# A change to a kernel

A Trainium2 kernel in raw Bass. Each change is traced through the code before it is run; then its result is given, and at the end why.

## The inputs

From the reference program:

~~~python
kernel_name = 'mk_conv_seq_d1_conv_nchw256_r2_2ba782'
_drawn_inputs = setup_inputs
def setup_inputs(seed: int=0):
    np.random.seed(seed)
    _w = jnp.asarray
    def _rec_inputs():
        import jax
        import jax.numpy as jnp
        _gk = jax.random.key(seed)
        x = -0.0002928 + 1 * jax.random.normal(jax.random.fold_in(_gk, 1), (4, 128, 32, 32), jnp.float32)
        return x
    x = _rec_inputs()
    def _L0_conv_setup():
        import jax, jax.numpy as jnp
        import numpy as np
        GN_GROUPS = 8
        GN_EPS = 1e-05
        def _group_norm(x, w, b):
            B, C, H, W = x.shape
            g = x.reshape(B, GN_GROUPS, C // GN_GROUPS, H * W)
            mean = g.mean(axis=(2, 3), keepdims=True)
            var = g.var(axis=(2, 3), keepdims=True)
            g = (g - mean) * jax.lax.rsqrt(var + GN_EPS)
            h = g.reshape(B, C, H * W)
            return h * w[None, :, None] + b[None, :, None]
        key = jax.random.key(seed)
        ks = jax.random.split(key, 11)
        B, C, H, W = (4, 128, 32, 32)
        s = 1.0 / np.sqrt(C)
        inp = {'x': jax.random.normal(ks[0], (B, C, H, W), dtype=jnp.float32), 'gn_w': jnp.ones((C,), jnp.float32), 'gn_b': jnp.zeros((C,), jnp.float32), 'qw': jax.random.normal(ks[1], (C, C), jnp.float32) * s, 'qb': jnp.zeros((C,), jnp.float32), 'kw': jax.random.normal(ks[2], (C, C), jnp.float32) * s, 'kb': jnp.zeros((C,), jnp.float32), 'vw': jax.random.normal(ks[3], (C, C), jnp.float32) * s, 'vb': jnp.zeros((C,), jnp.float32), 'pw': jax.random.normal(ks[4], (C, C), jnp.float32) * s, 'pb': jnp.zeros((C,), jnp.float32)}
        return inp
    _L0_conv_all = _L0_conv_setup()
    _L0_conv_in = {k: v for k, v in _L0_conv_all.items() if k in ('gn_w', 'gn_b', 'qw', 'qb', 'kw', 'kb', 'vw', 'vb', 'pw', 'pb')}
    del _L0_conv_all
    return {'x': x, 'L0_conv_gn_w': _L0_conv_in['gn_w'], 'L0_conv_gn_b': _L0_conv_in['gn_b'], 'L0_conv_qw': _L0_conv_in['qw'], 'L0_conv_qb': _L0_conv_in['qb'], 'L0_conv_kw': _L0_conv_in['kw'], 'L0_conv_kb': _L0_conv_in['kb'], 'L0_conv_vw': _L0_conv_in['vw'], 'L0_conv_vb': _L0_conv_in['vb'], 'L0_conv_pw': _L0_conv_in['pw'], 'L0_conv_pb': _L0_conv_in['pb']}
def setup_inputs(seed=0):
    import zlib
    import numpy as np
    out = dict(_drawn_inputs(seed))
    spreads = {'L0_conv_gn_w': (1.0, 0.2),
     'L0_conv_gn_b': (0.0, 0.1),
     'L0_conv_qb': (0.0, 0.734),
     'L0_conv_kb': (0.0, 0.8),
     'L0_conv_vb': (0.0, 0.1),
     'L0_conv_pb': (0.0, 0.1)}
    factors = {}
    for name, (base, spread) in spreads.items():
        noise = np.random.default_rng([zlib.crc32(name.encode()), seed]).standard_normal(out[name].shape)
        drawn = base * np.exp(spread * noise) if base else spread * noise
        out[name] = jnp.asarray(drawn.astype(out[name].dtype))
    for name, factor in factors.items():
        out[name] = (out[name] * factor).astype(out[name].dtype)
    return out
~~~

## The kernel

This version passes the check below. Lines that stand in the diff are not repeated here, as marked.

~~~python
from contextlib import ExitStack
import concourse.bass as bass
from concourse import mybir
from concourse.alu_op_type import AluOpType as ALU
F32 = mybir.dt.float32
F32R = mybir.dt.float32r
ACT = mybir.ActivationFunctionType
AX = mybir.AxisListType
P = 128
Q = 32
NQ = P // Q
GROUPS = 8
EPS = 1e-5
# ... lines 14 to 22 stand in the diff
    CQ = CH * Q
# ... lines 24 to 35 stand in the diff
        def psum(name, shape):
            return ctx.enter_context(nc.psum_tensor(name, shape, F32))
# ... lines 38 to 45 stand in the diff
        out_bias = sb("out_bias", [P, 1])
        ident = sb("ident", [P, P])
        group_mean = sb("group_mean", [P, P])
        minus_half = sb("minus_half", [P, 1])
# ... lines 50 to 56 stand in the diff
        gmean = sb("gmean", [P, 1])
        dmean = sb("dmean", [P, 1])
        cvar = sb("cvar", [P, 1])
        gvar = sb("gvar", [P, 1])
        rstd = sb("rstd", [P, 1])
        gscale = sb("gscale", [P, 1])
        gms = sb("gms", [P, 1])
        gshift = sb("gshift", [P, 1])
        h = sb("h", [P, 2, N])
        h_hi = sb("h_hi", [P, N], F32R)
        h_lo = sb("h_lo", [P, N], F32R)
        qk_hi = sb("qk_hi", [P, 2, N], F32R)
        qk_lo = sb("qk_lo", [P, 2, N], F32R)
        v_hi = sb("v_hi", [P, 2, KT, P], F32R)
        v_lo = sb("v_lo", [P, 2, KT, P], F32R)
        negmax = sb("negmax", [P, CH])
# ... lines 73 to 99 stand in the diff
        scores_psum, negmax_ready, probs_ready, blocks_ready = map(sem, ("scores_psum", "negmax_ready", "probs_ready", "blocks_ready"))
        moved = [sem(f"moved{a}") for a in range(NQ)]
# ... lines 102 to 119 stand in the diff
                            sp.wait_ge(p_hi_ready, CH * (b - 1) + 2 * (a + 1))
# ... lines 121 to 153 stand in the diff
                for f in range(HALVES):
                    cs = slice(BANK * f, BANK * (f + 1))
                    pe.matmul(S[:, 1, cs], wqk_lo[:, 0, :], h_hi[:, cs], start=True, stop=False)
                    pe.matmul(S[:, 1, cs], wqk_hi[:, 0, :], h_hi[:, cs], start=False, stop=False)
                    pe.matmul(S[:, 1, cs], wqk_hi[:, 0, :], h_lo[:, cs], start=False, stop=True).then_inc(q_psum, 1)
# ... lines 159 to 166 stand in the diff
                    pe.wait_ge(q_hi_ready, 2 * (b + 1))
# ... lines 168 to 173 stand in the diff
                    pe.matmul(S[:, c % 2, ks], qk_hi[:, 0, qs], qk_hi[:, 1, ks], start=True, stop=False)
                    pe.matmul(S[:, c % 2, ks], qk_hi[:, 0, qs], qk_lo[:, 1, ks], start=False, stop=False)
                for f in range(HALVES):
                    ks = slice(BANK * f, BANK * (f + 1))
                    last = pe.matmul(S[:, c % 2, ks], qk_lo[:, 0, qs], qk_hi[:, 1, ks], start=False, stop=True)
                last.then_inc(scores_psum, 1)
            def value_part(m):
                b, n = m // CH, m % CH
                a, half = n // 2, n % 2
                if n == 0:
                    pe.wait_ge(v_hi_ready, VP * (b + 1))
                    pe.wait_ge(v_lo_ready, VP * (b + 1))
                if n % 4 == 0 and b > 0:
                    pe.wait_ge(normed_ready, 2 * (b - 1) + n // 4 + 1)
                pe.wait_ge(p_hi_ready, m + 1)
                pe.wait_ge(p_lo_ready, m + 1)
                for u in range(PT):
                    t = PT * half + u
                    pe.matmul(ACC[:, a, :], v_hi[:, b % 2, t, :], p_hi[:, m % RING, u, :], start=(t == 0), stop=False)
                    pe.matmul(ACC[:, a, :], v_hi[:, b % 2, t, :], p_lo[:, m % RING, u, :], start=False, stop=False)
                    last = pe.matmul(ACC[:, a, :], v_lo[:, b % 2, t, :], p_hi[:, m % RING, u, :],
                                     start=False, stop=(t == KT - 1))
                last.then_inc(part_done, 1)
            def broadcast_rden(k):
                b, g = k // 2, k % 2
# ... lines 199 to 273 stand in the diff
                    cs = slice(BANK * f, BANK * (f + 1))
                    act.activation(qk_hi[:, 0, cs], S[:, 1, cs], ACT.Identity, bias=qb_scaled[:, :]).then_inc(q_hi_ready, 1)
# ... lines 276 to 282 stand in the diff
                act.activation(probs[:, c % 2, :], S[:, c % 2, :], ACT.Exp, bias=negmax[:, i:i + 1],
                               accum_out=den[:, i:i + 1]).then_inc(probs_ready, 1)
            def split_probs(m):
                b, n = m // CH, m % CH
                a, half = n // 2, n % 2
                if half == 0:
                    act.wait_ge(moved[a], MOVED * (b + 1))
                if m >= RING:
                    act.wait_ge(part_done, m - RING + 1)
                    act.wait_ge(p_lo_ready, m - RING + 1)
# ... lines 293 to 342 stand in the diff
                    dve.wait_ge(gmean_psum, b)
                    dve.wait_ge(cvar_ready, b)
                dve.bn_aggr(chan[:, :], bn[:, :, :].rearrange("p a b -> p (a b)")).then_inc(chan_ready, 1)
            def channel_vars(b):
# ... lines 347 to 353 stand in the diff
                dve.scalar_tensor_tensor(cvar[:, :], dmean[:, :], dmean[:, 0:1], chan[:, 1:2], ALU.mult, ALU.add)\
# ... lines 355 to 376 stand in the diff
                    cs = slice(BANK * f, BANK * (f + 1))
                    dve.scalar_tensor_tensor(qk_lo[:, 0, cs], S[:, 1, cs], qb_scaled[:, :], qk_hi[:, 0, cs].bitcast(F32),
                                             ALU.add, ALU.subtract).then_inc(q_lo_ready, 1)
            def row_max(c):
                i = c % CH
                dve.wait_ge(scores_psum, c + 1)
                dve.tensor_reduce(negmax[:, i:i + 1], S[:, c % 2, :], AX.X, ALU.max, negate=True)\
                   .then_inc(negmax_ready, 1)
            def transpose_blocks(c):
                b, i = c // CH, c % CH
                dve.wait_ge(probs_ready, c + 1)
# ... lines 388 to 399 stand in the diff
                dve.wait_ge(part_done, CH * b + 4 * (half + 1))
                dve.wait_ge(bc_ready, 2 * (b + 1))
                if b > 0:
                    dve.wait_ge(out_ready, 2 * (b - 1) + half + 1)
                a = slice(2 * half, 2 * half + 2)
                dve.tensor_tensor(normed[:, half, :].rearrange("p (c a q) -> p c a q", c=CH, a=2),
                                  ACC[:, a, :].rearrange("p a (c q) -> p c a q", c=CH),
                                  rden_bc[:, :].rearrange("p (c a q) -> p c a q", c=CH, a=NQ)[:, :, a, :], ALU.mult)\
                   .then_inc(normed_ready, 1)
# ... lines 409 to 475 stand in the diff
                pool.wait_ge(p_hi_ready, m + 1)
                pool.tensor_tensor(p_lo[:, m % RING], pT[:, a, PT * half:PT * (half + 1), :],
                                   p_hi[:, m % RING].bitcast(F32), ALU.subtract).then_inc(p_lo_ready, 1)
            def add_residual(b, half):
                pool.wait_ge(normed_ready, 2 * b + half + 1)
                pool.wait_ge(resid_ready, b + 1)
                xs = x_sb[:, b, :].rearrange("p (c h r) -> p c h r", c=CH, h=2)[:, :, half, :]
                pool.tensor_tensor(xs, normed[:, half, :].rearrange("p (c r) -> p c r", c=CH), xs, ALU.add)\
                    .then_inc(out_ready, 1)
            pool.memset(ident[:, :], 0.0).then_inc(gm_ready, 1)
            pool.wait_ge(gm_ready, 1)
            pool.affine_select(out=ident[:, :], in_=ident[:, :], compare_op=ALU.not_equal, fill=1.0, base=0,
                               pattern=[[-1, P]], channel_multiplier=1).then_inc(ident_ready, 1)
            gm = group_mean[:, :].rearrange("p (g c) -> p g c", g=GROUPS)
            pool.memset(group_mean[:, :], 1.0 / CPG).then_inc(gm_ready, 1)
            pool.wait_ge(gm_ready, 2)
            pool.affine_select(out=gm, in_=gm, compare_op=ALU.is_ge, fill=0.0, base=0,
                               pattern=[[-CPG, GROUPS], [0, CPG]], channel_multiplier=1).then_inc(ident_ready, 1)
            pool.wait_ge(ident_ready, 2)
# ... lines 495 to 514 stand in the diff
    import concourse.bacc as bacc
    from concourse.bass_utils import run_bass_kernel_spmd
# ... lines 517 to 525 stand in the diff
    ins = {n: nc.dram_tensor(n, a.shape, mybir.dt.from_np(a.dtype), kind="ExternalInput").ap()
           for n, a in arrays.items()}
    out = nc.dram_tensor("out", arrays["x"].shape, F32, kind="ExternalOutput").ap()
    build(nc, **ins, out=out)
    got = run_bass_kernel_spmd(nc, [arrays], core_ids=[0])
    return got.results[0]["out"].reshape(B, C, H, W)
~~~

## The check

Each version is built for the chip and then run in the instruction-level simulator with its race detector on. The run must end, and the outputs must be finite and agree with the reference within bounds. A version can fail by a data race, a semaphore race, a deadlock, NaN or inf, wrong values, a read of memory that it has not written, or a refusal by the build. The simulator fills memory that was never written with NaN and refuses most reads of bytes that still belong to an earlier tile. The race detector takes semaphore waits and drains, with what follows from them, as order. Queue order serves between TensorE's matmuls and transposes, except in the row-tile case below; on another engine it does not order a compute instruction's write after an earlier compute instruction's read, whatever the distance. It also counts as data races, when nothing orders them, two engines on one PSUM bank and 32-partition quadrant, reads included; two matmuls from different row tiles of one tiling mode into one bank and quadrant; and two Pool instructions in which different Q7 cores both read or both write the same 16 partitions, the cores being counted from each operand's start partition. A wait on an engine's compute instruction covers its earlier compute instructions. Most reads of SBUF or PSUM bytes last written under another tensor's name are refused, padding included.

## Change 1, to the kernel above

~~~diff
--- before.py
+++ after.py
@@ -14,9 +14,11 @@
 BANK = 512
 LAG = 12
 AHEAD = 2
-V_STEP = LAG - 10
+V_STEP = LAG - 9
 RING = 3
-def build(nc, x, gn_w, gn_b, qw, qb, kw, kb, vw, vb, pw, pb, out):
+TAIL_SPLIT = (1, 1, 2, 1, 1, 1, 1)
+TAIL_MULTIPLIED = (1, 2, 1, 2, 2)
+def build(nc, x, vectors, weights, out):
     B, C, N = x.shape
     CH = N // P
     KT = CH
@@ -24,12 +26,16 @@
     HALVES = N // BANK
     PT = KT // 2
     GC = BANK // P
-    VP = 4
+    VP = 2
     VT = KT // VP
     SCALE = float(C) ** -0.5
     CPG = C // GROUPS
     STEPS = B * CH
-    assert C == P and HALVES == 2 and 2 * NQ == CH and 2 * CQ == BANK and CQ * PT == N
+    L = B - 1
+    PAIRS = CH // 2
+    PN = 2 * P
+    DIRECT = CH * L
+    assert B > 2 and B % 2 == 0 and C == P and HALVES == 2 and 2 * NQ == CH and 2 * CQ == BANK and CQ * PT == N
     with ExitStack() as ctx:
         def sb(name, shape, dt=F32):
             return ctx.enter_context(nc.sbuf_tensor(name, shape, dt))
@@ -38,8 +44,8 @@
         def sem(name):
             return ctx.enter_context(nc.semaphore(name))
         x_sb = sb("x_sb", [P, B, N])
-        w_nat = sb("w_nat", [P, 4, P])
-        rows = sb("rows", [6, P])
+        w_in = sb("w_in", [P, 4, P])
+        QW, KW, PW, VW = range(4)
         cols = sb("cols", [P, 6])
         GNW, GNB, QB, KB, VB, PB = range(6)
         qb_scaled = sb("qb_scaled", [P, 1])
@@ -50,7 +56,6 @@
         warm = sb("warm", [P, 1])
         wqk_hi = sb("wqk_hi", [P, 2, P], F32R)
         wqk_lo = sb("wqk_lo", [P, 2, P], F32R)
-        pwT = sb("pwT", [P, P])
         wpv = sb("wpv", [P, P])
         bn = sb("bn", [P, HALVES, 6])
         chan = sb("chan", [P, 2])
@@ -73,27 +78,33 @@
         den = sb("den", [P, CH])
         rden = sb("rden", [P, 2, CH])
         probs = sb("probs", [P, 2, N])
-        blocks = sb("blocks", [P, 2, NQ, KT, CH, Q])
         pT = sb("pT", [P, NQ, KT, CQ])
         p_hi = sb("p_hi", [P, RING, PT, CQ], F32R)
         p_lo = sb("p_lo", [P, RING, PT, CQ], F32R)
         rden_bc = sb("rden_bc", [P, N])
         normed = sb("normed", [P, 2, BANK])
+        vL_hi, vL_lo = (v[:, :].rearrange("p (t c) -> p t c", t=KT) for v in (h_hi, h_lo))
+        rdenL_bc = h[:, (L + 1) % 2, :]
+        blocks = [sb("blocks0", [P, NQ, KT, CH, Q]), None]
+        with nc.sbuf_tensor("blocks1", [P, NQ, KT, CH, Q], F32) as blocks1:
+            blocks[1] = blocks1
+        pair_hi = sb("pair_hi", [P, 2, KT, 2, P], F32R)
+        pair_lo = sb("pair_lo", [P, 2, KT, 2, P], F32R)
         S = psum("S", [P, 2, N])
         ACC = psum("ACC", [P, NQ, CQ])
         BC = psum("BC", [P, BANK])
         VT_PS = psum("VT_PS", [P, BANK])
-        w_psum = [S[:, n // 2, BANK * (n % 2):BANK * (n % 2) + P] for n in range(4)]
-        x0_loaded, xs_loaded, w_loaded, rows_loaded = map(sem, ("x0_loaded", "xs_loaded", "w_loaded", "rows_loaded"))
+        pair_out = [VT_PS[:, 0:PN], VT_PS[:, PN:2 * PN], VT_PS[:, 0:PN], ACC[:, 0, :]]
+        x0_loaded = [sem(f"x0_loaded{f}") for f in range(HALVES)]
+        xs_loaded, w_loaded, cols_loaded = map(sem, ("xs_loaded", "w_loaded", "cols_loaded"))
         ident_ready, gm_ready, half_ready = map(sem, ("ident_ready", "gm_ready", "half_ready"))
-        cols_psum, cols_ready, qbs_ready = map(sem, ("cols_psum", "cols_ready", "qbs_ready"))
-        wT_psum, wqk_hi_ready, wqk_lo_ready = map(sem, ("wT_psum", "wqk_hi_ready", "wqk_lo_ready"))
-        pwT_ready, wpv_psum, wpv_ready = map(sem, ("pwT_ready", "wpv_psum", "wpv_ready"))
-        bias_psum, bias_ready = map(sem, ("bias_psum", "bias_ready"))
+        qbs_ready, wqk_hi_ready, wqk_lo_ready = map(sem, ("qbs_ready", "wqk_hi_ready", "wqk_lo_ready"))
+        pv_psum, wpv_ready, bias_ready = map(sem, ("pv_psum", "wpv_ready", "bias_ready"))
         bn_ready, chan_ready, gmean_psum, gmean_ready = map(sem, ("bn_ready", "chan_ready", "gmean_psum", "gmean_ready"))
         dmean_ready, cvar_ready, gvar_psum, gvar_ready = map(sem, ("dmean_ready", "cvar_ready", "gvar_psum", "gvar_ready"))
         rstd_ready, gscale_ready, gms_ready, gshift_ready = map(sem, ("rstd_ready", "gscale_ready", "gms_ready", "gshift_ready"))
-        h_ready, h_hi_ready, h_lo_ready, resid_ready = map(sem, ("h_ready", "h_hi_ready", "h_lo_ready", "resid_ready"))
+        h_ready, h_hi_ready, h_lo_ready = map(sem, ("h_ready", "h_hi_ready", "h_lo_ready"))
+        resid_ready = sem("resid_ready")
         k_psum, k_hi_ready, k_lo_ready = map(sem, ("k_psum", "k_hi_ready", "k_lo_ready"))
         q_psum, q_hi_ready, q_lo_ready = map(sem, ("q_psum", "q_hi_ready", "q_lo_ready"))
         v_psum, v_hi_ready, v_lo_ready = map(sem, ("v_psum", "v_hi_ready", "v_lo_ready"))
@@ -102,18 +113,30 @@
         MOVED = 16 * NQ
         p_hi_ready, p_lo_ready, part_done = map(sem, ("p_hi_ready", "p_lo_ready", "part_done"))
         rden_ready, bc_psum, bc_ready = map(sem, ("rden_ready", "bc_psum", "bc_ready"))
+        pT_psum, pair_hi_ready, pair_lo_ready, pair_done = map(sem, ("pT_psum", "pair_hi_ready", "pair_lo_ready", "pair_done"))
+        pair_normed, pair_out_ready = map(sem, ("pair_normed", "pair_out_ready"))
         normed_ready, out_ready, stored = map(sem, ("normed_ready", "out_ready", "stored"))
+        def parts_of(c, lag, tail):
+            t = c - CH * (L - 1) - lag
+            if t < 0:
+                return range(max(c - lag, 0), max(c - lag + 1, 0))
+            first = CH * (L - 1) + sum(tail[:t])
+            return range(first, first + sum(tail[t:t + 1]))
+        def parts_split(c):
+            return parts_of(c, LAG - AHEAD, TAIL_SPLIT)
+        def parts_multiplied(c):
+            return parts_of(c, LAG, TAIL_MULTIPLIED)
         block = ctx.enter_context(nc.Block())
         @block.sync
         def _(sp):
-            sp.dma_start(x_sb[:, 0, :], x[0]).then_inc(x0_loaded, 16)
-            for n, v in enumerate((gn_w, gn_b, qb, kb, vb, pb)):
-                sp.dma_start(rows[n:n + 1, :], v.rearrange("(a c) -> a c", a=1)).then_inc(rows_loaded, 16)
-            for n, w in enumerate((qw, kw, vw, pw)):
-                sp.dma_start(w_nat[:, n, :], w).then_inc(w_loaded, 16)
+            for f in range(HALVES):
+                cs = slice(BANK * f, BANK * (f + 1))
+                sp.dma_start(x_sb[:, 0, cs], x[0, :, cs]).then_inc(x0_loaded[f], 16)
+            sp.dma_start(cols[:, :], vectors).then_inc(cols_loaded, 16)
+            sp.dma_start(w_in[:, :, :], weights.rearrange("n a b -> a n b")).then_inc(w_loaded, 16)
             sp.dma_start(x_sb[:, 1:B, :], x[1:B].rearrange("b c n -> c b n")).then_inc(xs_loaded, 16)
-            for b in range(B + 1):
-                if b < B:
+            for b in range(B):
+                if b < L:
                     sp.wait_ge(blocks_ready, CH * (b + 1))
                     for a in range(NQ):
                         if b > 0:
@@ -121,33 +144,38 @@
                             sp.wait_ge(p_lo_ready, CH * (b - 1) + 2 * (a + 1))
                         for j in range(NQ):
                             sp.dma_start(pT[Q * j:Q * (j + 1), a].rearrange("p t n -> p (t n)"),
-                                         blocks[Q * a:Q * (a + 1), b % 2, j].rearrange("p t c q -> p (t c q)"))\
+                                         blocks[b % 2][Q * a:Q * (a + 1), j].rearrange("p t c q -> p (t c q)"))\
                               .then_inc(moved[a], 16)
-                if b > 0:
+                if 0 < b < L:
                     sp.wait_ge(out_ready, 2 * b)
                     sp.dma_start(out[b - 1], x_sb[:, b - 1, :]).then_inc(stored, 16)
-            sp.wait_ge(stored, 16 * B)
+            sp.wait_ge(pair_out_ready, 2)
+            sp.dma_start(out[L, :, 0:BANK], x_sb[:, L, 0:BANK]).then_inc(stored, 16)
+            sp.wait_ge(out_ready, 2 * L)
+            sp.dma_start(out[L - 1], x_sb[:, L - 1, :]).then_inc(stored, 16)
+            for r in range(PAIRS // 2, PAIRS):
+                sp.wait_ge(pair_out_ready, r + 1)
+                cs = slice(PN * r, PN * (r + 1))
+                sp.dma_start(out[L, :, cs], x_sb[:, L, cs]).then_inc(stored, 16)
+            sp.wait_ge(stored, 16 * (B + PAIRS // 2))
         @block.tensor
         def _(pe):
             def group_means(b):
                 pe.wait_ge(chan_ready, b + 1)
-                pe.matmul(BC[:, 0:1], group_mean[:, :], chan[:, 0:1], start=True, stop=True).then_inc(gmean_psum, 1)
+                pe.matmul(VT_PS[:, 0:1], group_mean[:, :], chan[:, 0:1], start=True, stop=True).then_inc(gmean_psum, 1)
             def group_vars(b):
                 pe.wait_ge(cvar_ready, b + 1)
-                pe.matmul(BC[:, 2:3], group_mean[:, :], cvar[:, :], start=True, stop=True).then_inc(gvar_psum, 1)
+                pe.matmul(VT_PS[:, 2:3], group_mean[:, :], cvar[:, :], start=True, stop=True).then_inc(gvar_psum, 1)
             def project_k(b):
                 if b > 0:
                     pe.wait_ge(probs_ready, CH * b - 1)
-                pe.wait_ge(h_hi_ready, b + 1)
-                for f in range(HALVES):
+                for f in range(HALVES):
+                    pe.wait_ge(h_hi_ready, HALVES * b + f + 1)
+                    pe.wait_ge(h_lo_ready, HALVES * b + f + 1)
                     cs = slice(BANK * f, BANK * (f + 1))
                     pe.matmul(S[:, 0, cs], wqk_hi[:, 1, :], h_hi[:, cs], start=True, stop=False)
                     pe.matmul(S[:, 0, cs], wqk_lo[:, 1, :], h_hi[:, cs], start=False, stop=False)
-                pe.wait_ge(h_lo_ready, b + 1)
-                for f in range(HALVES):
-                    cs = slice(BANK * f, BANK * (f + 1))
-                    last = pe.matmul(S[:, 0, cs], wqk_hi[:, 1, :], h_lo[:, cs], start=False, stop=True)
-                last.then_inc(k_psum, 1)
+                    pe.matmul(S[:, 0, cs], wqk_hi[:, 1, :], h_lo[:, cs], start=False, stop=True).then_inc(k_psum, 1)
             def project_q(b):
                 if b > 0:
                     pe.wait_ge(probs_ready, CH * b)
@@ -159,8 +187,8 @@
             def scores(c):
                 b, i = c // CH, c % CH
                 if i == 0:
-                    pe.wait_ge(k_hi_ready, b + 1)
-                    pe.wait_ge(k_lo_ready, b + 1)
+                    pe.wait_ge(k_hi_ready, HALVES * (b + 1))
+                    pe.wait_ge(k_lo_ready, HALVES * (b + 1))
                     pe.wait_ge(q_hi_ready, 2 * b + 1)
                     pe.wait_ge(q_lo_ready, 2 * b + 1)
                 if i == 1:
@@ -168,6 +196,9 @@
                     pe.wait_ge(q_lo_ready, 2 * (b + 1))
                 if c >= 2:
                     pe.wait_ge(probs_ready, c - 1)
+                if c >= DIRECT + 2:
+                    pe.wait_ge(pair_hi_ready, 2 * (c - 1 - DIRECT))
+                    pe.wait_ge(pair_lo_ready, 2 * (c - 1 - DIRECT))
                 qs = slice(P * i, P * (i + 1))
                 for f in range(HALVES):
                     ks = slice(BANK * f, BANK * (f + 1))
@@ -199,75 +230,110 @@
                 pe.wait_ge(rden_ready, k + 1)
                 if k > 0:
                     pe.wait_ge(bc_ready, k)
-                pe.wait_ge(gvar_ready, min(b + 3, B))
+                else:
+                    pe.wait_ge(bias_ready, 1)
+                    pe.wait_ge(wpv_ready, 1)
                 for c in range(GC):
                     col = rden[:, b % 2, GC * g + c:GC * g + c + 1]
                     last = pe.transpose(BC[:, P * c:P * (c + 1)], col.to_broadcast([P, P]), ident[:, :])
                 last.then_inc(bc_psum, 1)
+            def transpose_probs(c):
+                pe.wait_ge(probs_ready, c + 1)
+                for t in range(KT):
+                    last = pe.transpose(S[:, c % 2, P * t:P * (t + 1)], probs[:, c % 2, P * t:P * (t + 1)], ident[:, :])
+                    if t % (KT // 2) == KT // 2 - 1:
+                        last.then_inc(pT_psum, 1)
+            def value_pair(r, half):
+                if half == 0:
+                    pe.wait_ge(v_hi_ready, VP * B)
+                    pe.wait_ge(v_lo_ready, VP * B)
+                    pe.wait_ge(pair_hi_ready, 4 * (r + 1))
+                    pe.wait_ge(pair_lo_ready, 4 * (r + 1))
+                    if r == 2:
+                        pe.wait_ge(pair_normed, 2)
+                    if r == 3:
+                        pe.wait_ge(normed_ready, 2 * L - 1)
+                for t in range(PT * half, PT * (half + 1)):
+                    hi, lo = (p[:, r % 2, t].rearrange("p d q -> p (d q)") for p in (pair_hi, pair_lo))
+                    pe.matmul(pair_out[r], vL_hi[:, t, :], hi, start=(t == 0), stop=False)
+                    pe.matmul(pair_out[r], vL_hi[:, t, :], lo, start=False, stop=False)
+                    last = pe.matmul(pair_out[r], vL_lo[:, t, :], hi, start=False, stop=(t == KT - 1))
+                if half == 1:
+                    last.then_inc(pair_done, 1)
             def value_tiles(b, p):
                 if b + p > 0:
                     pe.wait_ge(v_hi_ready, VP * b + p)
                     pe.wait_ge(v_lo_ready, VP * b + p)
+                pe.wait_ge(gvar_ready, min(b + 2, B))
                 for u in range(VT):
                     t = VT * p + u
                     last = pe.matmul(VT_PS[:, P * u:P * (u + 1)], h[:, b % 2, P * t:P * (t + 1)], wpv[:, :],
                                      start=True, stop=True)
                 last.then_inc(v_psum, 1)
-            pe.wait_ge(ident_ready, 1)
-            pe.wait_ge(rows_loaded, 16 * 6)
-            pe.transpose(VT_PS[:, 0:6], rows[:, :], ident[0:6, 0:6]).then_inc(cols_psum, 1)
-            pe.wait_ge(w_loaded, 16 * 4)
-            for n, w in enumerate((0, 1, 3)):
-                pe.transpose(w_psum[n], w_nat[:, w, :], ident[:, :]).then_inc(wT_psum, 1)
             pe.wait_ge(gm_ready, 3)
             group_means(0)
             group_vars(0)
-            pe.wait_ge(pwT_ready, 1)
-            pe.matmul(w_psum[3], w_nat[:, 2, :], pwT[:, :], start=True, stop=True).then_inc(wpv_psum, 1)
-            pe.wait_ge(cols_ready, 1)
-            pe.wait_ge(gvar_ready, 1)
-            pe.matmul(BC[:, 0:1], pwT[:, :], cols[:, VB:VB + 1], start=True, stop=True).then_inc(bias_psum, 1)
+            pe.wait_ge(w_loaded, 16)
+            pe.matmul(BC[:, 0:P], w_in[:, VW, :], w_in[:, PW, :], start=True, stop=True)
+            pe.wait_ge(cols_loaded, 16)
+            pe.matmul(BC[:, P:P + 1], w_in[:, PW, :], cols[:, VB:VB + 1], start=True, stop=True).then_inc(pv_psum, 1)
             pe.wait_ge(wqk_hi_ready, 2)
             pe.wait_ge(wqk_lo_ready, 2)
-            pe.wait_ge(wpv_ready, 1)
             project_k(0)
             project_q(0)
-            for c in range(STEPS + LAG):
+            pe.wait_ge(ident_ready, 1)
+            for c in range(STEPS + 2):
                 b, i = c // CH, c % CH
-                if 0 < b < B and i == 0:
-                    project_q(b)
-                if i == 0 and c >= LAG:
-                    value_part(c - LAG)
+                if i == 0 and b < B:
+                    for m in parts_multiplied(c):
+                        value_part(m)
                 if c < STEPS:
                     scores(c)
-                if b < B - 1 and i == CH - 1:
+                if c > DIRECT and c <= STEPS:
+                    transpose_probs(c - 1)
+                if i != 0 or b == B:
+                    for m in parts_multiplied(c):
+                        value_part(m)
+                if c >= DIRECT + 3:
+                    value_pair((c - DIRECT - 3) // 2, (c - DIRECT - 3) % 2)
+                if b < L and i == CH - 1:
                     project_k(b + 1)
-                if i != 0 and c >= LAG:
-                    value_part(c - LAG)
-                if c >= CH and i in (LAG - CH + 1, LAG - CH + 2):
-                    broadcast_rden(2 * (b - 1) + i - (LAG - CH + 1))
-                if b < B - 1 and i == 1:
+                    project_q(b + 1)
+                if 0 < b < B and i in (1, 2):
+                    broadcast_rden(2 * (b - 1) + i - 1)
+                if c == DIRECT + GC + 1 or c == STEPS:
+                    broadcast_rden(2 * L + (c - DIRECT) // CH)
+                if b < L and i == 1:
+                    if b > 0:
+                        pe.wait_ge(v_hi_ready, VP * b)
+                        pe.wait_ge(v_lo_ready, VP * b)
+                    group_means(b + 1)
+                if b < L and i == 2:
+                    group_vars(b + 1)
+                if b < L and 0 <= i - V_STEP < VP:
                     if b == 0:
-                        pe.wait_ge(bias_ready, 1)
-                    else:
-                        pe.wait_ge(bc_ready, 2 * (b - 1))
-                    group_means(b + 1)
-                if b < B - 1 and i == 3:
-                    group_vars(b + 1)
-                if b < B and 0 <= i - V_STEP < VP:
+                        pe.wait_ge(wpv_ready, 1)
                     value_tiles(b, i - V_STEP)
+                if b == L and i < VP:
+                    value_tiles(L, i)
+            value_pair(PAIRS - 1, 1)
         @block.scalar
         def _(act):
-            def split_h(b):
-                act.wait_ge(h_ready, b + 1)
-                if b > 0:
-                    act.wait_ge(q_psum, 2 * b)
-                act.copy(h_hi[:, :], h[:, b % 2, :]).then_inc(h_hi_ready, 1)
+            def normalize_hi(b, f0, f1):
+                act.wait_ge(gshift_ready, b + 1)
+                if b > 0:
+                    act.wait_ge(q_psum, HALVES * b)
+                cs = slice(BANK * f0, BANK * f1)
+                act.activation(h_hi[:, cs], x_sb[:, b, cs], ACT.Identity, bias=gshift[:, :], scale=gscale[:, :])\
+                   .then_inc(h_hi_ready, f1 - f0)
             def add_k_bias(b):
-                act.wait_ge(k_psum, b + 1)
                 if b > 0:
                     act.wait_ge(scores_psum, CH * b)
-                act.activation(qk_hi[:, 1, :], S[:, 0, :], ACT.Identity, bias=cols[:, KB:KB + 1]).then_inc(k_hi_ready, 1)
+                for f in range(HALVES):
+                    act.wait_ge(k_psum, HALVES * b + f + 1)
+                    cs = slice(BANK * f, BANK * (f + 1))
+                    act.activation(qk_hi[:, 1, cs], S[:, 0, cs], ACT.Identity, bias=cols[:, KB:KB + 1])\
+                       .then_inc(k_hi_ready, 1)
             def add_q_bias(b):
                 for f in range(HALVES):
                     act.wait_ge(q_psum, 2 * b + f + 1)
@@ -276,7 +342,9 @@
             def exponentials(c):
                 i = c % CH
                 act.wait_ge(negmax_ready, c + 1)
-                if c >= 2:
+                if c >= DIRECT + 2:
+                    act.wait_ge(pT_psum, 2 * (c - 1 - DIRECT))
+                elif c >= 2:
                     act.wait_ge(blocks_ready, c - 1)
                 if c >= CH and i % GC == 0:
                     act.wait_ge(rden_ready, 2 * (c // CH - 1) + i // GC + 1)
@@ -293,50 +361,80 @@
                 act.copy(p_hi[:, m % RING], pT[:, a, PT * half:PT * (half + 1), :]).then_inc(p_hi_ready, 1)
             def split_v(b, p):
                 act.wait_ge(v_psum, VP * b + p + 1)
+                if b == L:
+                    act.copy(vL_hi[:, VT * p:VT * (p + 1), :],
+                             VT_PS[:, :].rearrange("p (t c) -> p t c", t=VT)).then_inc(v_hi_ready, 1)
+                    return
                 if b > 1:
-                    act.wait_ge(part_done, CH * (b - 1) - 1 + p // 2)
+                    act.wait_ge(part_done, CH * (b - 1) - 1 + p)
                 act.copy(v_hi[:, b % 2, VT * p:VT * (p + 1), :],
                          VT_PS[:, 0:VT * P].rearrange("p (t c) -> p t c", t=VT)).then_inc(v_hi_ready, 1)
+            def split_pairs(c):
+                r, d = (c - DIRECT) // 2, c % 2
+                for f in range(2):
+                    act.wait_ge(pT_psum, 2 * (c - DIRECT) + f + 1)
+                    if c == DIRECT and f == 0:
+                        for a in range(NQ):
+                            act.wait_ge(moved[a], MOVED * (L - 1))
+                    if r > 1:
+                        act.wait_ge(pair_done, r - 1)
+                        act.wait_ge(pair_lo_ready, 4 * (r - 1))
+                    ts = slice(PT * f, PT * (f + 1))
+                    act.copy(pair_hi[:, r % 2, ts, d, :], S[:, c % 2, BANK * f:BANK * (f + 1)]
+                             .rearrange("p (t q) -> p t q", t=PT)).then_inc(pair_hi_ready, 1)
             act.wait_ge(half_ready, 1)
             act.activation(warm[:, :], minus_half[:, :], ACT.Exp)
-            act.wait_ge(wT_psum, 1)
-            act.mul(wqk_hi[:, 0, :], w_psum[0], SCALE).then_inc(wqk_hi_ready, 1)
-            act.wait_ge(wT_psum, 2)
-            act.copy(wqk_hi[:, 1, :], w_psum[1]).then_inc(wqk_hi_ready, 1)
-            act.wait_ge(wT_psum, 3)
-            act.copy(pwT[:, :], w_psum[2]).then_inc(pwT_ready, 1)
-            split_h(0)
+            act.wait_ge(w_loaded, 16)
+            act.mul(wqk_hi[:, 0, :], w_in[:, QW, :], SCALE).then_inc(wqk_hi_ready, 1)
+            act.copy(wqk_hi[:, 1, :], w_in[:, KW, :]).then_inc(wqk_hi_ready, 1)
+            for f in range(HALVES):
+                normalize_hi(0, f, f + 1)
             act.wait_ge(qbs_ready, 1)
             add_k_bias(0)
             add_q_bias(0)
-            for c in range(STEPS + LAG):
+            for c in range(STEPS + 1):
                 b, i = c // CH, c % CH
                 if 0 < b < B and i == 0:
                     add_k_bias(b)
                     add_q_bias(b)
-                if 0 <= c + AHEAD - LAG < STEPS:
-                    split_probs(c + AHEAD - LAG)
+                if c > DIRECT:
+                    split_pairs(c - 1)
+                ahead = parts_split(c)
+                for m in list(ahead)[:1]:
+                    split_probs(m)
                 if c < STEPS:
                     exponentials(c)
+                for m in list(ahead)[1:]:
+                    split_probs(m)
                 if b < B and i == 1:
                     act.wait_ge(bias_ready, 1)
-                    act.wait_ge(h_ready, b + 1)
+                    act.wait_ge(h_ready, HALVES * (b + 1))
+                    act.wait_ge(h_hi_ready, HALVES * (b + 1))
                     act.activation(x_sb[:, b, :], x_sb[:, b, :], ACT.Identity, bias=out_bias[:, :])\
                        .then_inc(resid_ready, 1)
-                if b < B and 0 <= i - V_STEP < VP:
+                if b < L and 0 <= i - V_STEP < VP:
                     split_v(b, i - V_STEP)
-                if c >= CH and i in (LAG - CH + 1, LAG - CH + 2):
-                    g = i - (LAG - CH + 1)
+                if b == L and i < VP:
+                    split_v(b, i)
+                if 0 < b < B and i in (1, 2):
+                    g = i - 1
                     act.wait_ge(bc_psum, 2 * (b - 1) + g + 1)
                     if b > 1:
                         act.wait_ge(normed_ready, 2 * (b - 1))
                     act.copy(rden_bc[:, BANK * g:BANK * (g + 1)], BC[:, :]).then_inc(bc_ready, 1)
-                if b < B - 1 and i == CH - 2:
-                    split_h(b + 1)
+                if c == DIRECT + GC + 1 or c == STEPS:
+                    g = (c - DIRECT) // CH
+                    act.wait_ge(bc_psum, 2 * L + g + 1)
+                    act.wait_ge(v_psum, VP * L)
+                    act.copy(rdenL_bc[:, BANK * g:BANK * (g + 1)], BC[:, :]).then_inc(bc_ready, 1)
+                if b < L and i == CH - 3:
+                    normalize_hi(b + 1, 0, HALVES)
         @block.vector
         def _(dve):
             def channel_stats(b):
                 for f in range(HALVES):
+                    if b == 0:
+                        dve.wait_ge(x0_loaded[f], 16)
                     dve.bn_stats(bn[:, f, :], x_sb[:, b, BANK * f:BANK * (f + 1)]).then_inc(bn_ready, 1)
                 dve.wait_ge(bn_ready, HALVES * (b + 1))
                 if b > 0:
@@ -347,7 +445,7 @@
                 dve.wait_ge(gmean_psum, b + 1)
                 if b > 0:
                     dve.wait_ge(gms_ready, b)
-                dve.tensor_copy(gmean[:, :], BC[:, 0:1]).then_inc(gmean_ready, 1)
+                dve.tensor_copy(gmean[:, :], VT_PS[:, 0:1]).then_inc(gmean_ready, 1)
                 dve.wait_ge(gmean_ready, b + 1)
                 dve.tensor_tensor(dmean[:, :], chan[:, 0:1], gmean[:, :], ALU.subtract).then_inc(dmean_ready, 1)
                 dve.wait_ge(dmean_ready, b + 1)
@@ -355,22 +453,25 @@
                    .then_inc(cvar_ready, 1)
             def group_var(b):
                 dve.wait_ge(gvar_psum, b + 1)
-                dve.tensor_scalar(gvar[:, :], BC[:, 2:3], EPS, None, ALU.add).then_inc(gvar_ready, 1)
+                dve.tensor_scalar(gvar[:, :], VT_PS[:, 2:3], EPS, None, ALU.add).then_inc(gvar_ready, 1)
             def shift(b):
                 dve.wait_ge(gscale_ready, b + 1)
                 dve.tensor_tensor(gms[:, :], gmean[:, :], gscale[:, :], ALU.mult).then_inc(gms_ready, 1)
                 dve.wait_ge(gms_ready, b + 1)
                 dve.tensor_tensor(gshift[:, :], cols[:, GNB:GNB + 1], gms[:, :], ALU.subtract).then_inc(gshift_ready, 1)
-            def normalize(b):
+            def normalize(b, f0, f1):
                 dve.wait_ge(gshift_ready, b + 1)
                 if b > 0:
                     dve.wait_ge(v_psum, VP * b)
-                dve.tensor_scalar(h[:, b % 2, :], x_sb[:, b, :], gscale[:, :], gshift[:, :], ALU.mult, ALU.add)\
-                   .then_inc(h_ready, 1)
+                cs = slice(BANK * f0, BANK * f1)
+                dve.tensor_scalar(h[:, b % 2, cs], x_sb[:, b, cs], gscale[:, :], gshift[:, :], ALU.mult, ALU.add)\
+                   .then_inc(h_ready, f1 - f0)
             def split_k(b):
-                dve.wait_ge(k_hi_ready, b + 1)
-                dve.scalar_tensor_tensor(qk_lo[:, 1, :], S[:, 0, :], cols[:, KB:KB + 1], qk_hi[:, 1, :].bitcast(F32),
-                                         ALU.add, ALU.subtract).then_inc(k_lo_ready, 1)
+                for f in range(HALVES):
+                    dve.wait_ge(k_hi_ready, HALVES * b + f + 1)
+                    cs = slice(BANK * f, BANK * (f + 1))
+                    dve.scalar_tensor_tensor(qk_lo[:, 1, cs], S[:, 0, cs], cols[:, KB:KB + 1], qk_hi[:, 1, cs].bitcast(F32),
+                                             ALU.add, ALU.subtract).then_inc(k_lo_ready, 1)
             def split_q(b):
                 for f in range(HALVES):
                     dve.wait_ge(q_hi_ready, 2 * b + f + 1)
@@ -388,12 +489,15 @@
                 if i == 0 and b > 1:
                     for a in range(NQ):
                         dve.wait_ge(moved[a], MOVED * (b - 1))
-                dve.transpose(blocks[:, b % 2, :, :, i, :].rearrange("p j t q -> p t j q"),
+                dve.transpose(blocks[b % 2][:, :, :, i, :].rearrange("p j t q -> p t j q"),
                               probs[:, c % 2, :].rearrange("p (t j q) -> p t j q", t=KT, j=NQ)).then_inc(blocks_ready, 1)
+            def invert_denominators(c):
+                b, i = c // CH, c % CH
                 if i % GC == GC - 1:
                     g = i // GC
                     if b > 1:
                         dve.wait_ge(bc_psum, 2 * (b - 2) + g + 1)
+                    dve.wait_ge(probs_ready, c + 1)
                     dve.reciprocal(rden[:, b % 2, GC * g:GC * (g + 1)], den[:, GC * g:GC * (g + 1)])\
                        .then_inc(rden_ready, 1)
             def divide(b, half):
@@ -409,67 +513,105 @@
             def split_v(b, p):
                 dve.wait_ge(v_hi_ready, VP * b + p + 1)
                 ts = slice(VT * p, VT * (p + 1))
-                dve.tensor_tensor(v_lo[:, b % 2, ts, :], VT_PS[:, 0:VT * P].rearrange("p (t c) -> p t c", t=VT),
-                                  v_hi[:, b % 2, ts, :].bitcast(F32), ALU.subtract).then_inc(v_lo_ready, 1)
+                hi, lo = (vL_hi, vL_lo) if b == L else (v_hi[:, b % 2], v_lo[:, b % 2])
+                dve.tensor_tensor(lo[:, ts, :], VT_PS[:, :].rearrange("p (t c) -> p t c", t=VT),
+                                  hi[:, ts, :].bitcast(F32), ALU.subtract).then_inc(v_lo_ready, 1)
+            def split_pairs(c):
+                r, d = (c - DIRECT) // 2, c % 2
+                for f in range(2):
+                    dve.wait_ge(pair_hi_ready, 2 * (c - DIRECT) + f + 1)
+                    if r > 1:
+                        dve.wait_ge(pair_done, r - 1)
+                    ts = slice(PT * f, PT * (f + 1))
+                    dve.tensor_tensor(pair_lo[:, r % 2, ts, d, :], S[:, c % 2, BANK * f:BANK * (f + 1)]
+                                      .rearrange("p (t q) -> p t q", t=PT),
+                                      pair_hi[:, r % 2, ts, d, :].bitcast(F32), ALU.subtract).then_inc(pair_lo_ready, 1)
+            def finish_pair(r):
+                dve.wait_ge(bc_ready, 2 * L + r // 2 + 1)
+                dve.wait_ge(pair_done, r + 1)
+                cs = slice(PN * r, PN * (r + 1))
+                dve.tensor_tensor(rdenL_bc[:, cs], pair_out[r], rdenL_bc[:, cs], ALU.mult).then_inc(pair_normed, 1)
+                dve.wait_ge(pair_normed, r + 1)
+                dve.wait_ge(resid_ready, B)
+                dve.tensor_tensor(x_sb[:, L, cs], rdenL_bc[:, cs], x_sb[:, L, cs], ALU.add).then_inc(pair_out_ready, 1)
             dve.memset(minus_half[:, :], -0.5).then_inc(half_ready, 1)
-            dve.wait_ge(x0_loaded, 16)
             channel_stats(0)
-            dve.wait_ge(cols_psum, 1)
-            dve.tensor_copy(cols[:, :], VT_PS[:, 0:6]).then_inc(cols_ready, 1)
-            dve.wait_ge(cols_ready, 1)
+            dve.wait_ge(cols_loaded, 16)
             dve.tensor_scalar(qb_scaled[:, :], cols[:, QB:QB + 1], SCALE, None, ALU.mult).then_inc(qbs_ready, 1)
             channel_vars(0)
             group_var(0)
-            for w, scale in ((0, SCALE), (1, 1.0)):
+            for w, scale in ((QW, SCALE), (KW, 1.0)):
                 dve.wait_ge(wqk_hi_ready, w + 1)
-                dve.scalar_tensor_tensor(wqk_lo[:, w, :], w_psum[w], scale, wqk_hi[:, w, :].bitcast(F32),
+                dve.scalar_tensor_tensor(wqk_lo[:, w, :], w_in[:, w, :], scale, wqk_hi[:, w, :].bitcast(F32),
                                          ALU.mult, ALU.subtract).then_inc(wqk_lo_ready, 1)
             shift(0)
-            normalize(0)
-            dve.wait_ge(wpv_psum, 1)
-            dve.tensor_copy(wpv[:, :], w_psum[3]).then_inc(wpv_ready, 1)
-            dve.wait_ge(bias_psum, 1)
-            dve.tensor_tensor(out_bias[:, :], BC[:, 0:1], cols[:, PB:PB + 1], ALU.add).then_inc(bias_ready, 1)
+            for f in range(HALVES):
+                normalize(0, f, f + 1)
+                dve.wait_ge(h_ready, f + 1)
+                dve.wait_ge(h_hi_ready, f + 1)
+                cs = slice(BANK * f, BANK * (f + 1))
+                dve.tensor_tensor(h_lo[:, cs], h[:, 0, cs], h_hi[:, cs].bitcast(F32), ALU.subtract).then_inc(h_lo_ready, 1)
+            dve.wait_ge(pv_psum, 1)
+            dve.tensor_copy(wpv[:, :], BC[:, 0:P]).then_inc(wpv_ready, 1)
+            dve.tensor_tensor(out_bias[:, :], BC[:, P:P + 1], cols[:, PB:PB + 1], ALU.add).then_inc(bias_ready, 1)
             split_k(0)
             split_q(0)
-            dve.wait_ge(xs_loaded, 16)
-            for c in range(STEPS + LAG + 1):
+            for c in range(STEPS + 1):
                 b, i = c // CH, c % CH
-                if c > 0 and i == 0 and b <= B:
-                    transpose_blocks(c - 1)
                 if 0 < b < B and i == 0:
                     split_k(b)
                     split_q(b)
+                    transpose_blocks(c - 1)
+                    invert_denominators(c - 1)
                 if c < STEPS:
                     row_max(c)
-                if i > 0 and c < STEPS:
+                if 0 < c <= DIRECT and i > 0:
                     transpose_blocks(c - 1)
-                if c >= LAG + 4 and (c - LAG) % 4 == 0:
+                    invert_denominators(c - 1)
+                if c > DIRECT:
+                    split_pairs(c - 1)
+                    invert_denominators(c - 1)
+                if CH + LAG <= c + 4 and c < STEPS and (c - LAG) % 4 == 0 and c >= LAG + 4:
                     m = c - LAG - 4
                     divide(m // CH, m % CH // 4)
-                if b < B - 1 and i == 0:
+                if b < L and i == 1:
+                    if b == 0:
+                        dve.wait_ge(xs_loaded, 16)
                     channel_stats(b + 1)
-                if b < B - 1 and i == 2:
+                if b < L and i == 2:
                     channel_vars(b + 1)
-                if b < B - 1 and i == 4:
+                if b < L and i == 3:
                     group_var(b + 1)
-                if b < B and 0 <= i - V_STEP < VP:
+                if b < L and 0 <= i - V_STEP < VP:
                     split_v(b, i - V_STEP)
-                if b < B - 1 and i == 5:
+                if b == L and i < VP:
+                    split_v(b, i)
+                if b < L and i == 4:
                     shift(b + 1)
-                    normalize(b + 1)
+                    normalize(b + 1, 0, HALVES)
+                if c == DIRECT + 7:
+                    divide(L - 1, 0)
+                    finish_pair(0)
+                    finish_pair(1)
+            divide(L - 1, 1)
+            finish_pair(2)
+            finish_pair(3)
         @block.gpsimd
         def _(pool):
             def group_scale(b):
                 pool.wait_ge(gvar_ready, b + 1)
                 if b > 0:
-                    pool.wait_ge(h_ready, b)
+                    pool.wait_ge(h_ready, HALVES * b)
+                    pool.wait_ge(h_hi_ready, HALVES * b)
                 pool.tensor_tensor(rstd[:, :], gvar[:, :], minus_half[:, :], ALU.pow).then_inc(rstd_ready, 1)
                 pool.wait_ge(rstd_ready, b + 1)
                 pool.tensor_tensor(gscale[:, :], rstd[:, :], cols[:, GNW:GNW + 1], ALU.mult).then_inc(gscale_ready, 1)
             def split_h(b):
-                pool.wait_ge(h_hi_ready, b + 1)
-                pool.tensor_tensor(h_lo[:, :], h[:, b % 2, :], h_hi[:, :].bitcast(F32), ALU.subtract).then_inc(h_lo_ready, 1)
+                pool.wait_ge(h_ready, HALVES * (b + 1))
+                pool.wait_ge(h_hi_ready, HALVES * (b + 1))
+                pool.wait_ge(q_psum, HALVES * b)
+                pool.tensor_tensor(h_lo[:, :], h[:, b % 2, :], h_hi[:, :].bitcast(F32), ALU.subtract)\
+                    .then_inc(h_lo_ready, HALVES)
             def split_probs(m):
                 n = m % CH
                 a, half = n // 2, n % 2
@@ -495,20 +637,22 @@
             pool.affine_select(out=gm, in_=gm, compare_op=ALU.is_ge, fill=0.0, base=CPG - 1,
                                pattern=[[CPG, GROUPS], [0, CPG]], channel_multiplier=-1).then_inc(gm_ready, 1)
             pool.wait_ge(half_ready, 1)
-            pool.wait_ge(cols_ready, 1)
+            pool.wait_ge(cols_loaded, 16)
             group_scale(0)
-            split_h(0)
-            for c in range(STEPS + LAG + 1):
+            for c in range(STEPS + 1):
                 b, i = c // CH, c % CH
-                if 0 <= c + AHEAD - LAG < STEPS:
-                    split_probs(c + AHEAD - LAG)
-                if b < B - 1 and i == 4:
+                for m in parts_split(c):
+                    split_probs(m)
+                if b < L and i == 3:
                     group_scale(b + 1)
-                if b < B - 1 and i == CH - 2:
+                if b < L and i == CH - 3:
                     split_h(b + 1)
-                if c >= LAG + 4 and (c - LAG) % 4 == 0:
+                if c >= LAG + 4 and (c - LAG) % 4 == 0 and c < STEPS:
                     m = c - LAG - 4
                     add_residual(m // CH, m % CH // 4)
+                if c == DIRECT + 7:
+                    add_residual(L - 1, 0)
+            add_residual(L - 1, 1)
 def kernel(x, L0_conv_gn_w, L0_conv_gn_b, L0_conv_qw, L0_conv_qb, L0_conv_kw, L0_conv_kb,
            L0_conv_vw, L0_conv_vb, L0_conv_pw, L0_conv_pb):
     import numpy as np
@@ -517,9 +661,8 @@
     B, C, H, W = x.shape
     given = {
         "x": np.asarray(x).reshape(B, C, H * W),
-        "gn_w": L0_conv_gn_w, "gn_b": L0_conv_gn_b, "qw": L0_conv_qw, "qb": L0_conv_qb,
-        "kw": L0_conv_kw, "kb": L0_conv_kb, "vw": L0_conv_vw, "vb": L0_conv_vb,
-        "pw": L0_conv_pw, "pb": L0_conv_pb,
+        "vectors": np.stack([L0_conv_gn_w, L0_conv_gn_b, L0_conv_qb, L0_conv_kb, L0_conv_vb, L0_conv_pb], axis=1),
+        "weights": np.stack([np.transpose(L0_conv_qw), np.transpose(L0_conv_kw), np.transpose(L0_conv_pw), L0_conv_vw]),
     }
     arrays = {name: np.ascontiguousarray(a) for name, a in given.items()}
     nc = bacc.Bacc("TRN2", target_bir_lowering=False, num_devices=1)
~~~

### Trace

1. The hunks, in order.
   - Constants: `V_STEP` 2→3, `LAG` stays 12, tail tables added; `VP` 4→2, so VT=4. L=3, PAIRS=4, PN=256, DIRECT=24, STEPS=32.
   - Buffers: `w_in` replaces `w_nat`; `rows` and `pwT` go. `vL_hi/vL_lo` alias `h_hi/h_lo`, and `rdenL_bc` aliases `h[:,0]`. `blocks1` is released before `pair_hi/pair_lo` are allocated.
   - PSUM: group statistics move from BC to VT_PS, the weight product goes to BC, and pair outputs go to VT_PS and ACC[:,0].
   - Semaphores: x0_loaded is split per half, cols_loaded, pv_psum and the pair semaphores are new, and h/k counts go per half.
   - Sync: packed loads, moves for b<3, new stores.
   - PE: transposes and pairs for batch 3, `project_q` moved to i=7, and reciprocal broadcasts moved from i=5,6 to i=1,2.
   - Scalar: h_hi straight from x, the same broadcast copies moved to i=1,2, and split_pairs.
   - Vector: h_lo of batch 0, split_pairs, finish_pair, and statistics moved.
   - Pool: per-half counts and tail schedule. Host: packed inputs.

2. Startup. `weights` stacks qT, kT, pT, v, matching `QW, KW, PW, VW = range(4)`. `w_in[:, VW]` as lhsT against pT gives the earlier product. The columns of `vectors` match GNW..PB. `cols` is read on DVE and Pool after `cols_loaded`, and on ScalarE after `qbs_ready`, which DVE raises after that wait. The BC writes are read after `pv_psum`, and `broadcast_rden(0)` waits bias_ready and wpv_ready. This closes.

3. Is VT_PS shared safely? For b=0, `group_means(1)` at c=1 follows `wqk_lo_ready` 2, which covers DVE's group_var(0) read. `group_vars(1)` at c=2 waits for cvar_ready 2, after the gmean copy. `value_tiles(0,0)` at c=3 waits for `gvar_ready, min(b + 2, B)` = 2. In the next batch group_means waits v_hi_ready and v_lo_ready at 2b. No two engines meet in that bank unordered.

4. v storage. `split_v(2,p)` writes v_hi[:,0] after part_done 7+p. p=0 covers t=0..3, last read by part 6; p=1 covers t=4..7, last read by part 7. Count 7 then 8 is exact. For batch 3 the write goes over h_hi, after `add_q_bias(3)` has waited for project_q(3). This closes.

5. Overlay. `blocks1` is 4·8·8·32·4 = 32768 bytes; pair_hi and pair_lo are 16384 each. Batch 1 alone uses blocks1. `split_pairs(24)` first waits `moved[a], MOVED * (L - 1)` = 128, so batches 0 and 1 have been moved. DVE's pair_lo follows pair_hi_ready. This closes.

6. Tail tables. Multiplied: c=28 →16, 29→17,18, 30→19, 31→20,21, 32→22,23. Split: 26→16, 27→17, 28→18,19, 29→20, 30→21, 31→22, 32→23. Each sums to 8. Split 19 needs part_done 17, and part 16 is at PE c=28; split 20 needs 18, and part 17 is at c=29. Both are reachable.

7. Pair outputs. Can finish_pair(0) read VT_PS while PE writes pair 1 there? At DVE c=31, split_pairs(30) has waited on pair_hi_ready 14, which follows transpose_probs(30), issued on PE after value_pair(1,1). value_pair(2,0) waits for pair_normed 2. Pair 3 goes to ACC bank 0 after normed_ready 5. Stores: 2+1+1+2 = 6, and 16·(4+2) = 96. These close.

8. The moved broadcast copies on ScalarE. The new code is `if 0 < b < B and i in (1, 2):`, then `act.wait_ge(bc_psum, 2 * (b - 1) + g + 1)`, then `if b > 1: act.wait_ge(normed_ready, 2 * (b - 1))`. The wait protects rden_bc until both divides of the batch before last have read it. Trips:
   - b=1: c=9,10, no normed wait.
   - b=2: c=17, waits bc_psum 3 and normed_ready 2.
   Formerly the b=2 trip stood at i=5, so c=21.

9. Who supplies normed_ready 2? DVE's guard is `(c - LAG) % 4 == 0 and c >= LAG+4`, with `m = c - LAG - 4`. c=16 gives divide(0,0), raising it to 1. c=20 gives divide(0,1), raising it to 2. There is no other call for batch 0. The question is whether DVE can reach c=20 while ScalarE stands at c=17.

10. State when ScalarE stops at c=17. It has issued add_k/q_bias(2), split_probs up to m=7 and exponentials(17), so probs_ready reaches 18. It then stands before its first rden_bc copy of the b=2 trip. PE's broadcast_rden(2) needs rden_ready 3 and bc_ready 2, both available, so bc_psum reaches 3 and only normed_ready holds it back.
   - DVE c=17: row_max(17), transpose_blocks(16): pass.
   - DVE c=18: scores(18) needs probs_ready 17; row_max(18) passes; transpose_blocks(17) needs `probs_ready, c + 1` = 18: passes.
   - DVE c=18 also runs channel_vars(3). Its mean comes from PE c=17, which passes.
   - DVE c=19: scores(19) needs probs_ready 18. On PE c=18, broadcast_rden(3) stands before it with `pe.wait_ge(bc_ready, k)` = 3, and bc_ready is 2. That bc_ready increment is the very copy ScalarE has not issued.
   So PE stops at c=18, before scores(19), and DVE stops in row_max(19).

11. Could another route break it? Even without the PE stop, transpose_blocks(18) on DVE at c=19 needs probs_ready 19, from ScalarE's exponentials(18), behind the blocked wait in program order. Part 7, needed by divide(0,1) as part_done 8, is also at PE c=19. Each engine executes its waits in program order. The cycle is ScalarE c=17 → DVE c=20 → PE/ScalarE c=18 → ScalarE c=17.

12. Does it depend on timing? No: normed_ready has one source at each count, and divide(0,1) is always after three more DVE trips. The guard `CH + LAG <= c + 4` means c≥16 and moves nothing earlier. The finding is a certain hang in batch 2.

13. Weighing. Aliases, banks, counts and tail tables close, and no unordered access was found before c=17. The one fault is that the copy was pulled forward four chunks while its normed_ready 2 wait still depends on a divide at c=20. The forecast is a deadlock with ScalarE waiting on normed_ready, PE on bc_ready and DVE on scores_psum.

Verdict before the run: it deadlocks (chance of passing: 3 in 100).

### Result

The version deadlocked.

~~~text
DeadlockException: Deadlock detected!
simulate(): machine quiescent with 38 timeline(s) still parked — deadlock:
  core 0 I-100: parked on SemWait { wait: SyncWait { sync_type: semaphore, id: 160, ant_name: Some("out_ready"), wait_mode: sem_ge_imm, wait_value: Some(2), wait_reg: None }, receive_overhead_ns: 0 }
  core 0 I-1279: parked on SemWait { wait: SyncWait { sync_type: semaphore, id: 159, ant_name: Some("normed_ready"), wait_mode: sem_ge_imm, wait_value: Some(2), wait_reg: None }, receive_overhead_ns: 8 }
  core 0 I-1694: parked on SemWait { wait: SyncWait { sync_type: semaphore, id: 139, ant_name: Some("scores_psum"), wait_mode: sem_ge_imm, wait_value: Some(20), wait_reg: None }, receive_overhead_ns: 7 }
  core 0 I-1909: parked on SemWait { wait: SyncWait { sync_type: semaphore, id: 147, ant_name: Some("p_hi_ready"), wait_mode: sem_ge_imm, wait_value: Some(9), wait_reg: None }, receive_overhead_ns: 35 }
[cut]
~~~

## Trying a fix

Steps 9 and 10 found it: ScalarE parks on `normed_ready` 2 at c=17 and DVE on `scores_psum` 20, before `divide(0,1)` at c=20. Chunks i=4,5 supply that divide. Unlike i=5,6, they keep broadcast 5 before 6 at c=29.

~~~diff
--- before.py
+++ after.py
@@ -300,6 +300,6 @@
                     project_k(b + 1)
                     project_q(b + 1)
-                if 0 < b < B and i in (1, 2):
-                    broadcast_rden(2 * (b - 1) + i - 1)
+                if 0 < b < B and i in (LAG - CH, LAG - CH + 1):
+                    broadcast_rden(2 * (b - 1) + i - (LAG - CH))
                 if c == DIRECT + GC + 1 or c == STEPS:
                     broadcast_rden(2 * L + (c - DIRECT) // CH)
@@ -417,6 +417,6 @@
                 if b == L and i < VP:
                     split_v(b, i)
-                if 0 < b < B and i in (1, 2):
-                    g = i - 1
+                if 0 < b < B and i in (LAG - CH, LAG - CH + 1):
+                    g = i - (LAG - CH)
                     act.wait_ge(bc_psum, 2 * (b - 1) + g + 1)
                     if b > 1:
~~~

ScalarE now asks for `normed_ready` 2 at c=20 and 4 at c=28, where DVE raises them without needing the copies held back. Divides of batch 1 find `bc_ready` 4 by c=24, those of batch 2 find 6 by c=31. At c=29 broadcasts 5 and 6 follow in order. The tight tail is the main risk: a second deadlock or race there, hidden until now, could still show. Chance of passing: 85 in 100.

The patched version passed the check.

The pass confirms that the copies at i=4,5 break the cycle and that no second fault showed in the tail; the patched version was not run on a chip. It cures the fault and adds no wait. It gives up three of the four chunks by which the change advanced the broadcasts. The divide that ScalarE waits for at c=20 stands in DVE's chunk i=4 alone; chunk i=5 does not supply it. A second `rden_bc` buffer, with its waits adjusted, would also break the cycle, but it needs 4 KiB more per partition. The SBUF tensors of this version already take about 205.5 KiB, and the Trainium skill's page on SBUF gives about 208 KiB as usable, so room would have to be found first; it was not run. That i=5,6 would fail was not run, nor was either hunk alone.

## Why change 1 failed

Each engine meets its waits in program order, so the producer of an awaited count must not need work that stands behind the wait. The rule comes from the code. Before the change the guard placed the copy at i=5, one trip after the second divide of the earlier batch, and the same wait was harmless. The cycle lies in the program's own semaphores, so a chip would hang too (not run).

The trace in hindsight. Steps 8 to 10 decided it, and both the message and the pass of the patched version bear them out. PE's wait on `bc_ready` is not printed and rests on the code.

The doubts that steps 2 to 7 close, on aliases, the overlay, VT_PS sharing and the tail tables, lie in lines that the patched version keeps, and its pass settles them for the checker.

To carry over. When a step of a software pipeline is moved to another trip, recompute for every batch in which its wait is active, the tail included, the trip at which each awaited count is produced, and check that the producer does not need work standing behind the moved wait.
